# A change to a kernel

A Trainium2 kernel in Tile. Each change is traced through the code before it is run; then its result is given, and at the end why.

## The inputs

The reference program's inputs, by name, type and shape:

~~~text
L0_attn_x: float32 [4, 2048, 512]
L0_attn_mu_r: float32 [512]
L0_attn_mu_k: float32 [512]
L0_attn_mu_v: float32 [512]
L0_attn_wkv_w: float32 [512]
L0_attn_wkv_u: float32 [512]
L0_attn_Wr: float32 [512, 512]
L0_attn_Wk: float32 [512, 512]
L0_attn_Wv: float32 [512, 512]
L0_attn_Wo: float32 [512, 512]
L0_ffn_W1: float32 [2048, 512]
L0_ffn_W2: float32 [512, 2048]
L0_ffn_W3: float32 [2048, 512]
~~~

## The kernel

This version passes the check below.

~~~python
from contextlib import ExitStack
import concourse.bass as bass
import concourse.tile as tile
from concourse import mybir
from concourse.bass import ds, ts
from concourse._compat import with_exitstack
F32 = mybir.dt.float32
AF = mybir.ActivationFunctionType
ALU = mybir.AluOpType
PSUM = bass.MemoryType.PSUM
DRAM = bass.MemoryType.DRAM
P = 128
H = 512
TB = 2 * H
TP = TB // P
OFF = 4
EPS = 1e-5
PP0 = -1e38
class InOrder:
    def __init__(self, tc, engine):
        self.tc, self.engine = tc, engine
    def __getattr__(self, op):
        issue = getattr(self.engine, op)
        def ordered(*args, **kwargs):
            return self.tc.keep_in_program_order(issue(*args, **kwargs))
        return ordered
@with_exitstack
def tile_rwkv_attn_hadamard_ffn(
    ctx: ExitStack,
    tc: tile.TileContext,
    x: bass.AP,
    xT: bass.AP,
    vecs: bass.AP,
    wrT: bass.AP,
    wkT: bass.AP,
    wvT: bass.AP,
    woT: bass.AP,
    w1T: bass.AP,
    w2T: bass.AP,
    w3T: bass.AP,
    had: bass.AP,
    outT: bass.AP,
    n_batch: int,
):
    nc = tc.nc
    NT, C = x.shape
    F = w1T.shape[1]
    NB = C // P
    KH = NB // 2
    NF = F // P
    NR = (NF + NB) // 2
    n_blocks = NT // TB
    per_batch = n_blocks // n_batch
    pe, dve, act, pool, sp = (InOrder(tc, e) for e in (nc.tensor, nc.vector, nc.scalar, nc.gpsimd, nc.sync))
    const = ctx.enter_context(tc.tile_pool(name="const", bufs=1))
    ring_a = ctx.enter_context(tc.tile_pool(name="ring_a", bufs=3))
    ring_b = ctx.enter_context(tc.tile_pool(name="ring_b", bufs=2))
    small = ctx.enter_context(tc.tile_pool(name="small", bufs=2))
    ps = ctx.enter_context(tc.tile_pool(name="ps", bufs=1, space=PSUM))
    dram = ctx.enter_context(tc.tile_pool(name="dram", bufs=1, space=DRAM))
    up_w = dram.tile([NF, P, 7, KH, P], F32, name="up_w")
    fold_w = dram.tile([NF, P, C], F32, name="fold_w")
    down_w = dram.tile([P, NR, 7, KH, P], F32, name="down_w")
    stat_d = dram.tile([n_blocks, 2, TB], F32, name="stat_d")
    hid = const.tile([P, NF, TB], F32, name="hid")
    xnT = const.tile([P, NB, OFF + TB], F32, name="xnT")
    tf = const.tile([P, 4, KH, H], F32, name="tf")
    r_sb, k_sb, v_sb = (const.tile([P, NB, TB], F32, name=n) for n in ("r_sb", "k_sb", "v_sb"))
    sa, sb = (const.tile([P, OFF + TB], F32, name=n) for n in ("sa", "sb"))
    e1b, e1 = (const.tile([P, TB], F32, name=n) for n in ("e1b", "e1"))
    banks = [ps.tile([P, H], F32, name=f"bank{b}") for b in range(8)]
    turn = [0]
    def bank():
        turn[0] += 1
        return banks[(turn[0] - 1) % 8]
    x_tok = k_sb.rearrange("p b t -> p (b t)").rearrange("p (t c) -> p t c", c=C)
    spread = v_sb[:, 0:2, :]
    stage = [v_sb[:, 2 + s // 2, ts(s % 2, H)] for s in range(4)]
    u2_of = [e1b[:, ts(g, H)] for g in range(KH)]
    x22_of = [e1[:, ts(g, H)] for g in range(KH)]
    mix_of = {1: tf.rearrange("p f k t -> p (f k t)").rearrange("p (b t) -> p b t", t=TB)}
    mix_of[2], mix_of[0] = hid[:, NF // 2 : NF // 2 + NB, :], hid[:, NF // 2 + NB : NF, :]
    vec = const.tile([P, 5, NB], F32, name="vec")
    omm = const.tile([P, 3, NB], F32, name="omm")
    weff = const.tile([P, NB], F32, name="weff")
    had_sb = const.tile([P, P], F32, name="had_sb")
    neg_half = const.tile([P, TP], F32, name="neg_half")
    carry = const.tile([P, NB, 3], F32, name="carry")
    def load_tokens(i):
        sp.dma_start(out=x_tok, in_=x[ds(i * TB, TB), :].rearrange("(p t) c -> p t c", p=P))
    def load_channels(i):
        sp.dma_start(out=xnT[:, :, OFF : OFF + TB], in_=xT[:, ds(i * TB, TB)].rearrange("(b p) t -> p b t", p=P))
    def statistics(i):
        st = small.tile([P, TP, nc.vector.BN_STATS_DIM], F32, tag="st", name=f"st_{i}")
        mv = small.tile([P, TP, nc.vector.BN_AGGR_DIM], F32, tag="mv", name=f"mv_{i}")
        rs = small.tile([P, 2, TP], F32, tag="rs", name=f"rs_{i}")
        for t in range(TP):
            dve.bn_stats(out=st[:, t, :], in_=x_tok[:, t, :])
        for t in range(TP):
            dve.bn_aggr(out=mv[:, t, :], in_=st[:, t, :])
        dve.tensor_scalar(rs[:, 0, :], mv[:, :, 1], EPS, None, ALU.add)
        pool.tensor_tensor(rs[:, 0, :], rs[:, 0, :], neg_half, ALU.pow)
        dve.scalar_tensor_tensor(rs[:, 1, :], mv[:, :, 0], -1.0, rs[:, 0, :], ALU.mult, ALU.mult)
        sp.dma_start(out=stat_d[i].rearrange("s (p t) -> p s t", p=P), in_=rs)
        sp.dma_start(out=spread, in_=stat_d[i].unsqueeze(0).to_broadcast([P, 2, TB]))
    def token_before(i):
        if i % per_batch == 0:
            dve.memset(xnT[:, :, OFF - 1 : OFF], 0.0)
        else:
            dve.tensor_copy(xnT[:, :, OFF - 1 : OFF], xnT[:, :, OFF + TB - 1 : OFF + TB])
    def normalize():
        for b in range(NB):
            eng = dve if b < KH else pool
            for s, op in ((0, ALU.mult), (1, ALU.add)):
                xb = xnT[:, b, OFF : OFF + TB]
                eng.tensor_tensor(xb, xb, spread[:, s, :], op)
    def mixed(kind):
        m = mix_of[kind]
        for b in range(NB):
            act.activation(m[:, b, :], xnT[:, b, OFF - 1 : OFF - 1 + TB], AF.Copy, scale=omm[:, kind, b : b + 1])
            dve.scalar_tensor_tensor(
                m[:, b, :], xnT[:, b, OFF : OFF + TB], vec[:, kind, b : b + 1], m[:, b, :], ALU.mult, ALU.add
            )
    def load_square(i, kind):
        t = ring_b.tile([P, NB, C], F32, tag="b", name=f"w_{i}_{kind}")
        sp.dma_start(out=t, in_=(wrT, wkT, wvT)[kind].rearrange("(b p) h -> p b h", p=P))
        return t
    def projected(kind, w, h, half):
        pt = bank()
        for b in range(NB):
            pe.matmul(
                pt, lhsT=w[:, b, ts(h, P)], rhs=mix_of[kind][:, b, ts(half, H)], start=(b == 0), stop=(b == NB - 1)
            )
        dst = (r_sb, k_sb, v_sb)[kind][:, h, ts(half, H)]
        if kind == 0:
            act.activation(dst, pt, AF.Tanh, scale=0.5)
        else:
            act.copy(dst, pt)
    def wkv(h):
        w_h, u_h = weff[:, h : h + 1], vec[:, 4, h : h + 1]
        r, k, v = r_sb[:, h, :], k_sb[:, h, :], v_sb[:, h, :]
        a0, a1, b0, b1 = sa[:, OFF - 1 : OFF - 1 + TB], sa[:, OFF : OFF + TB], sb[:, OFF - 1 : OFF - 1 + TB], sb[:, OFF : OFF + TB]
        first_a, first_b, last_a, last_b = a0[:, 0:1], b0[:, 0:1], a1[:, TB - 1 : TB], b1[:, TB - 1 : TB]
        tt, stt, scan, copy = dve.tensor_tensor, dve.scalar_tensor_tensor, dve.tensor_tensor_scan, dve.tensor_copy
        cy = [carry[:, h, n : n + 1] for n in range(3)]
        def exp(t):
            act.activation(t, t, AF.Exp)
        copy(first_a, cy[0])
        scan(a1, w_h.to_broadcast([P, TB]), k, first_a, ALU.add, ALU.max)
        tt(b1, k, a1, ALU.subtract)
        yield
        stt(e1b, a0, w_h, a1, ALU.add, ALU.subtract)
        stt(e1, k, u_h, a0, ALU.add, ALU.max)
        stt(k, k, u_h, e1, ALU.add, ALU.subtract)
        tt(e1, a0, e1, ALU.subtract)
        copy(cy[0], last_a)
        yield
        exp(b1)
        exp(e1b)
        yield
        copy(first_a, cy[1])
        tt(a1, b1, v, ALU.mult)
        scan(a1, e1b, a1, first_a, ALU.mult, ALU.add)
        copy(cy[1], last_a)
        yield
        exp(k)
        exp(e1)
        yield
        copy(first_b, cy[2])
        scan(b1, e1b, b1, first_b, ALU.mult, ALU.add)
        copy(cy[2], last_b)
        tt(v, k, v, ALU.mult)
        yield
        num, den = e1, e1b
        tt(den, e1, b0, ALU.mult)
        tt(den, den, k, ALU.add)
        dve.reciprocal(den[:, 0:H], den[:, 0:H])
        yield
        dve.reciprocal(den[:, H:TB], den[:, H:TB])
        yield
        tt(num, e1, a0, ALU.mult)
        tt(num, num, v, ALU.add)
        stt(r, r, 1.0, num, ALU.add, ALU.mult)
        stt(r, r, 0.5, den, ALU.mult, ALU.mult)
        yield
    def half_of(kh, half):
        return xnT[:, kh * KH : (kh + 1) * KH, OFF + half * H : OFF + (half + 1) * H]
    b11, b12, b21, b22 = half_of(0, 0), half_of(0, 1), half_of(1, 0), half_of(1, 1)
    t1, t2, t3, t4 = (tf[:, n] for n in range(4))
    def token_forms():
        sub = ALU.subtract
        pool.tensor_tensor(t1, b12, b11, sub)
        pool.tensor_tensor(t2, b22, t1, sub)
        pool.tensor_tensor(t3, b22, b12, sub)
        pool.tensor_tensor(t4, b21, t2, sub)
    def seven_forms(t):
        sub = ALU.subtract
        pool.tensor_tensor(t[:, 4], t[:, 6], t[:, 3], ALU.add)
        pool.tensor_tensor(t[:, 5], t[:, 4], t[:, 0], sub)
        pool.tensor_tensor(t[:, 2], t[:, 1], t[:, 5], sub)
        pool.tensor_tensor(t[:, 6], t[:, 0], t[:, 6], sub)
    def load_forms(i, j):
        t = ring_a.tile([P, 7, KH, P], F32, tag="a", name=f"up_{i}_{j}")
        if i:
            sp.dma_start(out=t, in_=up_w[j])
            return t
        for n, w, kh in ((0, w1T, 0), (1, w1T, 1), (6, w3T, 0), (3, w3T, 1)):
            src = w[kh * KH * P : (kh + 1) * KH * P, ts(j, P)]
            sp.dma_start(out=t[:, n], in_=src.rearrange("(b p) h -> p b h", p=P))
        seven_forms(t)
        return t
    def up(i, j, w, tail, step):
        if i == 0:
            sp.dma_start(out=up_w[j], in_=w)
        def product(pt, form, right, start):
            for b in range(KH):
                pe.matmul(
                    pt, lhsT=w[:, form, b, :], rhs=right[:, b, :], start=start and b == 0, stop=b == KH - 1,
                    skip_group_check=True,
                )
        h0, h1 = hid[:, j, 0:H], hid[:, j, H:TB]
        s5 = small.tile([P, H], F32, tag="s5", name=f"s5_{i}_{j}")
        pa, pf, pb, pc, pd = (bank() for _ in range(5))
        product(pa, 0, b11, True)
        act.copy(pb, pa)
        product(pf, 4, t1, True)
        act.copy(s5, pf)
        product(pb, 5, t2, False)
        act.copy(pc, pb)
        for f in tail:
            f()
        product(pa, 1, b21, False)
        act.activation(h0, pa, AF.Tanh, scale=0.5)
        product(pb, 6, t3, False)
        act.copy(pd, pb)
        dve.scalar_tensor_tensor(h0, h0, 1.0, pa, ALU.add, ALU.mult)
        step()
        dve.tensor_tensor(pb, pb, s5, ALU.add)
        product(pc, 2, b22, False)
        dve.tensor_tensor(pc, pc, s5, ALU.add)
        product(pd, 3, t4, False)
        step()
        return (
            lambda: act.activation(h1, pc, AF.Tanh, scale=0.5),
            lambda: dve.tensor_tensor(h0, h0, pd, ALU.mult),
            lambda: dve.scalar_tensor_tensor(h1, h1, 1.0, pc, ALU.add, ALU.mult),
            lambda: dve.tensor_tensor(h1, h1, pb, ALU.mult),
        )
    Q = C // 2
    fold_area = hid[:, 3:8, :].rearrange("p a t -> p (a t)")[:, 0 : (NF + 2) * Q].rearrange("p (s q) -> p s q", q=Q)
    def fold_load(q):
        sp.dma_start(out=fold_area[:, 0:NF, :], in_=w2T[:, ts(q, Q)].rearrange("(j p) c -> p j c", p=P))
    def fold_butterflies():
        cur, spare = list(range(NF)), [NF, NF + 1]
        s = 1
        while s < NF:
            for a in range(NF):
                if a & s:
                    continue
                b = a | s
                d = spare.pop(0)
                xa, xb = fold_area[:, cur[a], :], fold_area[:, cur[b], :]
                dve.tensor_tensor(fold_area[:, d, :], xa, xb, ALU.subtract)
                dve.tensor_tensor(xa, xa, xb, ALU.add)
                spare.append(cur[b])
                cur[b] = d
            s *= 2
        return cur
    def fold_products(q, cur):
        for n in range(NF // 2 + 1):
            pair = fold_area[:, 2 * n : 2 * n + 2, :].rearrange("p s q -> p (s q)")
            pt = bank()
            pe.matmul(pt, lhsT=had_sb, rhs=pair, start=True, stop=True)
            act.mul(pair, pt, 0.5 / float(F) ** 0.5)
        for j in range(NF):
            sp.dma_start(out=fold_w[j, :, ts(q, Q)], in_=fold_area[:, cur[j], :])
    def down_forms(n):
        t = ring_b.tile([P, 8, KH, P], F32, tag="b", name=f"df_{n}")
        for kh in range(2):
            if n < NF // 2:
                src = fold_w[kh * (NF // 2) + n]
            else:
                src = woT[ts(kh * KH + n - NF // 2, P), :]
            src = src.rearrange("p (m g c) -> p m g c", m=2, c=P)
            for mh, form in ((0, (0, 1)[kh]), (1, (6, 3)[kh])):
                sp.dma_start(out=t[:, form], in_=src[:, mh])
        seven_forms(t)
        sp.dma_start(out=down_w[:, n], in_=t[:, 0:7])
    def load_down(i, form):
        t = ring_b.tile([P, NR, KH, P], F32, tag="b", name=f"dw_{i}_{form}")
        sp.dma_start(out=t, in_=down_w[:, :, form])
        return t
    def rows(kh, half):
        n = NF // 2
        pieces = [hid[:, kh * n + 2 * a : kh * n + 2 * a + 2, ts(half, H)] for a in range(n // 2)]
        return pieces + [r_sb[:, kh * KH : (kh + 1) * KH, ts(half, H)]]
    def down(i, w_first, between, w_after):
        y11, y12, y21, y22 = rows(0, 0), rows(0, 1), rows(1, 0), rows(1, 1)
        w = {0: w_first}
        order = (0, 1, 4, 2, 5, 6, 3)
        def product(form, pts, right, start, then):
            k = order.index(form)
            w[k + 1] = load_down(i, order[k + 1]) if k < 6 else w_after()
            for g in range(KH):
                for n in range(NR):
                    pe.matmul(
                        pts[g], lhsT=w[k][:, n, g, :], rhs=right[n // 2][:, n % 2, :],
                        start=start and n == 0, stop=n == NR - 1, skip_group_check=True,
                    )
                then(g)
        def difference(out, x0, x1):
            for o, p0, p1 in zip(out, x0, x1):
                dve.tensor_tensor(o, p0, p1, ALU.subtract)
        def at(mh, g, half):
            return ts(mh * KH + g, P), ds(i * TB + half * H, H)
        def residual(slot, mh, g, half):
            c, t = at(mh, g, half)
            sp.dma_start(out=slot, in_=xT[c, t])
        def store(slot, mh, g, half):
            c, t = at(mh, g, half)
            sp.dma_start(out=outT[c, t], in_=slot)
        add = dve.tensor_tensor
        pa, pb, pc = ([bank() for _ in range(KH)] for _ in range(3))
        s5 = [small.tile([P, H], F32, tag="s5", name=f"s5_{i}_d{g}") for g in range(KH)]
        for g in range(KH):
            residual(stage[g], 0, g, 0)
        product(0, pa, y11, True, lambda g: act.copy(pb[g], pa[g]))
        difference(y11, y12, y11)
        next(between)
        def c11(g):
            add(stage[g], pa[g], stage[g], ALU.add)
            store(stage[g], 0, g, 0)
            residual(stage[2 + g], 0, g, 1)
            residual(x22_of[g], 1, g, 1)
        product(1, pa, y21, False, c11)
        product(4, pc, y11, True, lambda g: act.copy(s5[g], pc[g]))
        difference(y12, y22, y12)
        for g in range(KH):
            add(x22_of[g], x22_of[g], s5[g], ALU.add)
        next(between)
        product(2, pc, y22, False, lambda g: None)
        difference(y22, y22, y11)
        def u2(g):
            act.copy(u2_of[g], pb[g])
        product(5, pb, y22, False, u2)
        difference(y21, y21, y22)
        for g in range(KH):
            add(u2_of[g], u2_of[g], stage[2 + g], ALU.add)
            add(stage[2 + g], pc[g], u2_of[g], ALU.add)
            store(stage[2 + g], 0, g, 1)
            residual(stage[g], 1, g, 0)
        next(between)
        def c22(g):
            add(x22_of[g], pb[g], x22_of[g], ALU.add)
            store(x22_of[g], 1, g, 1)
        product(6, pb, y12, False, c22)
        def c21(g):
            add(stage[g], pb[g], stage[g], ALU.add)
            store(stage[g], 1, g, 0)
        product(3, pb, y21, False, c21)
        return w[7]
    load_tokens(0)
    load_channels(0)
    sp.dma_start(out=vec, in_=vecs.rearrange("p (v c) -> p v c", v=5))
    sp.dma_start(out=had_sb, in_=had)
    w_next = load_square(0, 1)
    pool.memset(neg_half, -0.5)
    statistics(0)
    dve.tensor_scalar(omm, vec[:, 0:3, :], -1.0, 1.0, ALU.mult, ALU.add)
    act.activation(weff, vec[:, 3, :], AF.Exp)
    dve.tensor_scalar(weff, weff, -1.0, None, ALU.mult)
    token_before(0)
    normalize()
    mixed(1)
    fold_load(0)
    for i in range(n_blocks):
        last = i + 1 == n_blocks
        if i % per_batch == 0:
            dve.memset(carry[:, :, 0:1], PP0)
            dve.memset(carry[:, :, 1:3], 0.0)
        pieces = (None for h in range(NB) for _ in wkv(h))
        def step():
            next(pieces, None)
        if i == 0:
            mixed(2)
            mixed(0)
            folded = fold_butterflies()
        for kind, after in ((1, 2), (2, 0), (0, None)):
            w = w_next
            if after is not None:
                w_next = load_square(i, after)
                if i:
                    mixed(after)
            if kind == 2:
                token_forms()
            for n in range(2 * NB):
                projected(kind, w, n // 2, n % 2)
                if i and kind == 2 and n in (2, 5):
                    step()
                if i and kind == 0 and n in (1, 4, 7):
                    step()
                if i == 0 and kind == 0 and n == 3:
                    fold_products(0, folded)
        forms = [load_forms(i, 0), load_forms(i, 1)]
        tail = ()
        for j in range(NF):
            if j + 2 < NF:
                forms.append(load_forms(i, j + 2))
            if i == 0 and j == 0:
                fold_load(1)
                folded = fold_butterflies()
            if i == 0 and j == 2:
                for f in tail:
                    f()
                tail = ()
                fold_products(1, folded)
            if i == 0 and 3 <= j < 3 + NR:
                down_forms(j - 3)
            if j == NF - 2:
                w_next = load_down(i, 0)
            tail = up(i, j, forms[j], tail, step)
        for f in tail:
            f()
        for _ in pieces:
            pass
        def next_tokens():
            if not last:
                token_before(i + 1)
                load_channels(i + 1)
                statistics(i + 1)
            yield
            if not last:
                normalize()
            yield
            if not last:
                mixed(1)
            yield
        if not last:
            load_tokens(i + 1)
        w_next = down(i, w_next, next_tokens(), lambda: None if last else load_square(i + 1, 1))
def kernel(**inputs):
    import numpy as np
    import concourse.bacc as bacc
    from concourse.bass_utils import run_bass_kernel_spmd
    a = {n.split("_", 1)[1]: np.asarray(v) for n, v in inputs.items()}
    x = a["attn_x"]
    B, T, C = x.shape
    vecs = np.stack([a["attn_" + n] for n in ("mu_r", "mu_k", "mu_v", "wkv_w", "wkv_u")])
    vecs = vecs.reshape(5, C // P, P).transpose(2, 0, 1).reshape(P, 5 * (C // P))
    had = np.ones((1, 1), np.float32)
    while had.shape[0] < P:
        had = np.block([[had, had], [had, -had]])
    arrays = {
        "x": x.reshape(B * T, C),
        "xT": x.reshape(B * T, C).T,
        "vecs": vecs,
        "wrT": a["attn_Wr"].T,
        "wkT": a["attn_Wk"].T,
        "wvT": a["attn_Wv"].T,
        "woT": a["attn_Wo"].T,
        "w1T": a["ffn_W1"].T,
        "w2T": a["ffn_W2"].T,
        "w3T": a["ffn_W3"].T,
        "had": had,
    }
    arrays = {n: np.ascontiguousarray(v) for n, v in arrays.items()}
    nc = bacc.Bacc("TRN2", target_bir_lowering=False, num_devices=1)
    args = {
        n: nc.dram_tensor(n, v.shape, mybir.dt.from_np(v.dtype), kind="ExternalInput").ap() for n, v in arrays.items()
    }
    out = nc.dram_tensor("out", (C, B * T), F32, kind="ExternalOutput").ap()
    with tile.TileContext(nc) as tc:
        tile_rwkv_attn_hadamard_ffn(tc, **args, outT=out, n_batch=B)
    r = run_bass_kernel_spmd(nc, [arrays], core_ids=[0])
    return r.results[0]["out"].T.reshape(B, T, C)
~~~

## The check

Each version is built for the chip and then run in the instruction-level simulator with its race detector on. The run must end, and the outputs must be finite and agree with the reference within bounds. A version can fail by a data race, a semaphore race, a deadlock, NaN or inf, wrong values, a read of memory that it has not written, or a refusal by the build. The simulator fills memory that was never written with NaN and refuses most reads of bytes that still belong to an earlier tile. Tile gives a tile its slot at its first write; tiles of one tag take their slots in the order in which the code first writes them, while other ready work may be reordered; a deadlock over slots is found when the kernel is built.

## Change 1, to the kernel above

~~~diff
--- before.py
+++ after.py
@@ -31,20 +31,17 @@
     x: bass.AP,
     xT: bass.AP,
     vecs: bass.AP,
-    wrT: bass.AP,
-    wkT: bass.AP,
-    wvT: bass.AP,
-    woT: bass.AP,
-    w1T: bass.AP,
-    w2T: bass.AP,
-    w3T: bass.AP,
+    wrkv: bass.AP,
+    wup: bass.AP,
+    w2: bass.AP,
+    wo: bass.AP,
     had: bass.AP,
     outT: bass.AP,
     n_batch: int,
 ):
     nc = tc.nc
     NT, C = x.shape
-    F = w1T.shape[1]
+    F = wup.shape[0] * P
     NB = C // P
     KH = NB // 2
     NF = F // P
@@ -59,8 +56,7 @@
     ps = ctx.enter_context(tc.tile_pool(name="ps", bufs=1, space=PSUM))
     dram = ctx.enter_context(tc.tile_pool(name="dram", bufs=1, space=DRAM))
     up_w = dram.tile([NF, P, 7, KH, P], F32, name="up_w")
-    fold_w = dram.tile([NF, P, C], F32, name="fold_w")
-    down_w = dram.tile([P, NR, 7, KH, P], F32, name="down_w")
+    down_w = dram.tile([7, P, NR, KH, P], F32, name="down_w")
     stat_d = dram.tile([n_blocks, 2, TB], F32, name="stat_d")
     hid = const.tile([P, NF, TB], F32, name="hid")
     xnT = const.tile([P, NB, OFF + TB], F32, name="xnT")
@@ -79,51 +75,54 @@
     u2_of = [e1b[:, ts(g, H)] for g in range(KH)]
     x22_of = [e1[:, ts(g, H)] for g in range(KH)]
     mix_of = {1: tf.rearrange("p f k t -> p (f k t)").rearrange("p (b t) -> p b t", t=TB)}
-    mix_of[2], mix_of[0] = hid[:, NF // 2 : NF // 2 + NB, :], hid[:, NF // 2 + NB : NF, :]
+    mix_of[2], mix_of[0] = hid[:, 0:NB, :], hid[:, NB : 2 * NB, :]
     vec = const.tile([P, 5, NB], F32, name="vec")
     omm = const.tile([P, 3, NB], F32, name="omm")
     weff = const.tile([P, NB], F32, name="weff")
     had_sb = const.tile([P, P], F32, name="had_sb")
     neg_half = const.tile([P, TP], F32, name="neg_half")
     carry = const.tile([P, NB, 3], F32, name="carry")
-    def load_tokens(i):
-        sp.dma_start(out=x_tok, in_=x[ds(i * TB, TB), :].rearrange("(p t) c -> p t c", p=P))
-    def load_channels(i):
-        sp.dma_start(out=xnT[:, :, OFF : OFF + TB], in_=xT[:, ds(i * TB, TB)].rearrange("(b p) t -> p b t", p=P))
-    def statistics(i):
-        st = small.tile([P, TP, nc.vector.BN_STATS_DIM], F32, tag="st", name=f"st_{i}")
-        mv = small.tile([P, TP, nc.vector.BN_AGGR_DIM], F32, tag="mv", name=f"mv_{i}")
-        rs = small.tile([P, 2, TP], F32, tag="rs", name=f"rs_{i}")
-        for t in range(TP):
-            dve.bn_stats(out=st[:, t, :], in_=x_tok[:, t, :])
-        for t in range(TP):
+    def load_tokens(i, t0=0, n=TB):
+        dst = x_tok[:, t0 // P : (t0 + n) // P, :]
+        sp.dma_start(out=dst, in_=x[ds(i * TB + t0, n), :].rearrange("(p t) c -> p t c", p=P))
+    def load_channels(i, t0=0, n=TB):
+        dst = xnT[:, :, OFF + t0 : OFF + t0 + n]
+        sp.dma_start(out=dst, in_=xT[:, ds(i * TB + t0, n)].rearrange("(b p) t -> p b t", p=P))
+    def statistics(i, t0=0, n=TB):
+        m, key = n // P, f"{i}_{t0}"
+        st = small.tile([P, TP, nc.vector.BN_STATS_DIM], F32, tag="st", name=f"st_{key}")
+        mv = small.tile([P, TP, nc.vector.BN_AGGR_DIM], F32, tag="mv", name=f"mv_{key}")
+        rs = small.tile([P, 2, TP], F32, tag="rs", name=f"rs_{key}")
+        for t in range(m):
+            dve.bn_stats(out=st[:, t, :], in_=x_tok[:, t0 // P + t, :])
+        for t in range(m):
             dve.bn_aggr(out=mv[:, t, :], in_=st[:, t, :])
-        dve.tensor_scalar(rs[:, 0, :], mv[:, :, 1], EPS, None, ALU.add)
-        pool.tensor_tensor(rs[:, 0, :], rs[:, 0, :], neg_half, ALU.pow)
-        dve.scalar_tensor_tensor(rs[:, 1, :], mv[:, :, 0], -1.0, rs[:, 0, :], ALU.mult, ALU.mult)
-        sp.dma_start(out=stat_d[i].rearrange("s (p t) -> p s t", p=P), in_=rs)
-        sp.dma_start(out=spread, in_=stat_d[i].unsqueeze(0).to_broadcast([P, 2, TB]))
+        dve.tensor_scalar(rs[:, 0, 0:m], mv[:, 0:m, 1], EPS, None, ALU.add)
+        pool.tensor_tensor(rs[:, 0, 0:m], rs[:, 0, 0:m], neg_half[:, 0:m], ALU.pow)
+        dve.scalar_tensor_tensor(rs[:, 1, 0:m], mv[:, 0:m, 0], -1.0, rs[:, 0, 0:m], ALU.mult, ALU.mult)
+        far = stat_d[i, :, t0 : t0 + n]
+        sp.dma_start(out=far.rearrange("s (p t) -> p s t", p=P), in_=rs[:, :, 0:m])
+        sp.dma_start(out=spread[:, :, t0 : t0 + n], in_=far.unsqueeze(0).to_broadcast([P, 2, n]))
     def token_before(i):
         if i % per_batch == 0:
             dve.memset(xnT[:, :, OFF - 1 : OFF], 0.0)
         else:
             dve.tensor_copy(xnT[:, :, OFF - 1 : OFF], xnT[:, :, OFF + TB - 1 : OFF + TB])
-    def normalize():
+    def normalize(t0=0, n=TB):
         for b in range(NB):
             eng = dve if b < KH else pool
             for s, op in ((0, ALU.mult), (1, ALU.add)):
-                xb = xnT[:, b, OFF : OFF + TB]
-                eng.tensor_tensor(xb, xb, spread[:, s, :], op)
-    def mixed(kind):
-        m = mix_of[kind]
+                xb = xnT[:, b, OFF + t0 : OFF + t0 + n]
+                eng.tensor_tensor(xb, xb, spread[:, s, t0 : t0 + n], op)
+    def mixed(kind, t0=0, n=TB):
         for b in range(NB):
-            act.activation(m[:, b, :], xnT[:, b, OFF - 1 : OFF - 1 + TB], AF.Copy, scale=omm[:, kind, b : b + 1])
-            dve.scalar_tensor_tensor(
-                m[:, b, :], xnT[:, b, OFF : OFF + TB], vec[:, kind, b : b + 1], m[:, b, :], ALU.mult, ALU.add
-            )
+            m = mix_of[kind][:, b, t0 : t0 + n]
+            here, before = (xnT[:, b, OFF - d + t0 : OFF - d + t0 + n] for d in (0, 1))
+            act.activation(m, before, AF.Copy, scale=omm[:, kind, b : b + 1])
+            dve.scalar_tensor_tensor(m, here, vec[:, kind, b : b + 1], m, ALU.mult, ALU.add)
     def load_square(i, kind):
         t = ring_b.tile([P, NB, C], F32, tag="b", name=f"w_{i}_{kind}")
-        sp.dma_start(out=t, in_=(wrT, wkT, wvT)[kind].rearrange("(b p) h -> p b h", p=P))
+        sp.dma_start(out=t, in_=wrkv[kind])
         return t
     def projected(kind, w, h, half):
         pt = bank()
@@ -193,21 +192,21 @@
         pool.tensor_tensor(t2, b22, t1, sub)
         pool.tensor_tensor(t3, b22, b12, sub)
         pool.tensor_tensor(t4, b21, t2, sub)
-    def seven_forms(t):
+    def seven_forms(t, a11, a12, a22, a21):
         sub = ALU.subtract
-        pool.tensor_tensor(t[:, 4], t[:, 6], t[:, 3], ALU.add)
-        pool.tensor_tensor(t[:, 5], t[:, 4], t[:, 0], sub)
-        pool.tensor_tensor(t[:, 2], t[:, 1], t[:, 5], sub)
-        pool.tensor_tensor(t[:, 6], t[:, 0], t[:, 6], sub)
+        pool.tensor_tensor(t[1], a21, a22, ALU.add)
+        pool.tensor_tensor(t[2], t[1], a11, sub)
+        pool.tensor_tensor(t[3], a12, t[2], sub)
+        pool.tensor_tensor(t[0], a11, a21, sub)
+    def forms_in(t):
+        seven_forms([t[:, n] for n in range(3, 7)], *(t[:, n] for n in range(4)))
     def load_forms(i, j):
         t = ring_a.tile([P, 7, KH, P], F32, tag="a", name=f"up_{i}_{j}")
         if i:
             sp.dma_start(out=t, in_=up_w[j])
-            return t
-        for n, w, kh in ((0, w1T, 0), (1, w1T, 1), (6, w3T, 0), (3, w3T, 1)):
-            src = w[kh * KH * P : (kh + 1) * KH * P, ts(j, P)]
-            sp.dma_start(out=t[:, n], in_=src.rearrange("(b p) h -> p b h", p=P))
-        seven_forms(t)
+        else:
+            sp.dma_start(out=t[:, 0:4], in_=wup[j])
+            forms_in(t)
         return t
     def up(i, j, w, tail, step):
         if i == 0:
@@ -231,14 +230,14 @@
             f()
         product(pa, 1, b21, False)
         act.activation(h0, pa, AF.Tanh, scale=0.5)
-        product(pb, 6, t3, False)
+        product(pb, 3, t3, False)
         act.copy(pd, pb)
         dve.scalar_tensor_tensor(h0, h0, 1.0, pa, ALU.add, ALU.mult)
         step()
         dve.tensor_tensor(pb, pb, s5, ALU.add)
-        product(pc, 2, b22, False)
+        product(pc, 6, b22, False)
         dve.tensor_tensor(pc, pc, s5, ALU.add)
-        product(pd, 3, t4, False)
+        product(pd, 2, t4, False)
         step()
         return (
             lambda: act.activation(h1, pc, AF.Tanh, scale=0.5),
@@ -246,61 +245,64 @@
             lambda: dve.scalar_tensor_tensor(h1, h1, 1.0, pc, ALU.add, ALU.mult),
             lambda: dve.tensor_tensor(h1, h1, pb, ALU.mult),
         )
-    Q = C // 2
-    fold_area = hid[:, 3:8, :].rearrange("p a t -> p (a t)")[:, 0 : (NF + 2) * Q].rearrange("p (s q) -> p s q", q=Q)
-    def fold_load(q):
-        sp.dma_start(out=fold_area[:, 0:NF, :], in_=w2T[:, ts(q, Q)].rearrange("(j p) c -> p j c", p=P))
+    NP = NF // 2
+    fold = [hid[:, NP + n, :] for n in range(NP)]
+    def fold_load(n, m):
+        for a in range(n, m):
+            sp.dma_start(out=fold[a].rearrange("p (k c) -> p k c", c=C), in_=w2[:, a])
+    def fold_products(n, m):
+        for a in range(n, m):
+            for k in range(2):
+                part = fold[a][:, ts(k, C)]
+                pt = bank()
+                pe.matmul(pt, lhsT=had_sb, rhs=part, start=True, stop=True)
+                act.mul(part, pt, 0.5 / float(F) ** 0.5)
     def fold_butterflies():
-        cur, spare = list(range(NF)), [NF, NF + 1]
+        at, spare = list(fold), e1
         s = 1
-        while s < NF:
-            for a in range(NF):
+        while s < NP:
+            for a in range(NP):
                 if a & s:
                     continue
-                b = a | s
-                d = spare.pop(0)
-                xa, xb = fold_area[:, cur[a], :], fold_area[:, cur[b], :]
-                dve.tensor_tensor(fold_area[:, d, :], xa, xb, ALU.subtract)
+                xa, xb = at[a], at[a | s]
+                dve.tensor_tensor(spare, xa, xb, ALU.subtract)
                 dve.tensor_tensor(xa, xa, xb, ALU.add)
-                spare.append(cur[b])
-                cur[b] = d
+                at[a | s], spare = spare, xb
             s *= 2
-        return cur
-    def fold_products(q, cur):
-        for n in range(NF // 2 + 1):
-            pair = fold_area[:, 2 * n : 2 * n + 2, :].rearrange("p s q -> p (s q)")
-            pt = bank()
-            pe.matmul(pt, lhsT=had_sb, rhs=pair, start=True, stop=True)
-            act.mul(pair, pt, 0.5 / float(F) ** 0.5)
-        for j in range(NF):
-            sp.dma_start(out=fold_w[j, :, ts(q, Q)], in_=fold_area[:, cur[j], :])
-    def down_forms(n):
-        t = ring_b.tile([P, 8, KH, P], F32, tag="b", name=f"df_{n}")
-        for kh in range(2):
-            if n < NF // 2:
-                src = fold_w[kh * (NF // 2) + n]
-            else:
-                src = woT[ts(kh * KH + n - NF // 2, P), :]
-            src = src.rearrange("p (m g c) -> p m g c", m=2, c=P)
-            for mh, form in ((0, (0, 1)[kh]), (1, (6, 3)[kh])):
-                sp.dma_start(out=t[:, form], in_=src[:, mh])
-        seven_forms(t)
-        sp.dma_start(out=down_w[:, n], in_=t[:, 0:7])
+        for a in range(NP):
+            x0, x1 = at[a][:, 0:C], at[a][:, C : 2 * C]
+            dve.tensor_tensor(spare[:, 0:C], x0, x1, ALU.add)
+            dve.tensor_tensor(spare[:, C : 2 * C], x0, x1, ALU.subtract)
+            at[a], spare = spare, at[a]
+        return sorted(enumerate(at), key=lambda p: p[1] is not e1)
+    def down_forms(j, at):
+        n, a = at[j] if j < NP else (j, None)
+        t = ring_b.tile([P, 7, KH, P], F32, tag="b", name=f"df_{n}")
+        far = down_w[:, :, n].rearrange("f p k c -> p f k c")
+        if n < NP:
+            a = a.rearrange("p (k m g c) -> p k m g c", k=2, m=2, c=P)
+            seven_forms([t[:, f] for f in range(4)], a[:, 0, 0], a[:, 1, 0], a[:, 1, 1], a[:, 0, 1])
+            sp.dma_start(out=far[:, 0], in_=a[:, 0, 0])
+            sp.dma_start(out=far[:, 1:3], in_=a[:, 1])
+            sp.dma_start(out=far[:, 3:7], in_=t[:, 0:4])
+        else:
+            sp.dma_start(out=t[:, 0:4], in_=wo[n - NP])
+            forms_in(t)
+            sp.dma_start(out=far, in_=t)
     def load_down(i, form):
         t = ring_b.tile([P, NR, KH, P], F32, tag="b", name=f"dw_{i}_{form}")
-        sp.dma_start(out=t, in_=down_w[:, :, form])
+        sp.dma_start(out=t, in_=down_w[form])
         return t
     def rows(kh, half):
         n = NF // 2
         pieces = [hid[:, kh * n + 2 * a : kh * n + 2 * a + 2, ts(half, H)] for a in range(n // 2)]
         return pieces + [r_sb[:, kh * KH : (kh + 1) * KH, ts(half, H)]]
-    def down(i, w_first, between, w_after):
+    order = (0, 1, 4, 6, 5, 3, 2)
+    def down(i, w, between, w_after):
         y11, y12, y21, y22 = rows(0, 0), rows(0, 1), rows(1, 0), rows(1, 1)
-        w = {0: w_first}
-        order = (0, 1, 4, 2, 5, 6, 3)
-        def product(form, pts, right, start, then):
-            k = order.index(form)
-            w[k + 1] = load_down(i, order[k + 1]) if k < 6 else w_after()
+        def product(k, pts, right, start, then):
+            if k:
+                w.append(load_down(i, order[k + 1]) if k < 6 else w_after())
             for g in range(KH):
                 for n in range(NR):
                     pe.matmul(
@@ -333,16 +335,16 @@
             residual(stage[2 + g], 0, g, 1)
             residual(x22_of[g], 1, g, 1)
         product(1, pa, y21, False, c11)
-        product(4, pc, y11, True, lambda g: act.copy(s5[g], pc[g]))
+        product(2, pc, y11, True, lambda g: act.copy(s5[g], pc[g]))
         difference(y12, y22, y12)
         for g in range(KH):
             add(x22_of[g], x22_of[g], s5[g], ALU.add)
         next(between)
-        product(2, pc, y22, False, lambda g: None)
+        product(3, pc, y22, False, lambda g: None)
         difference(y22, y22, y11)
         def u2(g):
             act.copy(u2_of[g], pb[g])
-        product(5, pb, y22, False, u2)
+        product(4, pb, y22, False, u2)
         difference(y21, y21, y22)
         for g in range(KH):
             add(u2_of[g], u2_of[g], stage[2 + g], ALU.add)
@@ -353,26 +355,34 @@
         def c22(g):
             add(x22_of[g], pb[g], x22_of[g], ALU.add)
             store(x22_of[g], 1, g, 1)
-        product(6, pb, y12, False, c22)
+        product(5, pb, y12, False, c22)
         def c21(g):
             add(stage[g], pb[g], stage[g], ALU.add)
             store(stage[g], 1, g, 0)
-        product(3, pb, y21, False, c21)
+        product(6, pb, y21, False, c21)
         return w[7]
-    load_tokens(0)
-    load_channels(0)
+    load_tokens(0, 0, H)
+    sp.dma_start(out=had_sb, in_=had)
+    fold_load(0, 2)
+    load_channels(0, 0, H)
     sp.dma_start(out=vec, in_=vecs.rearrange("p (v c) -> p v c", v=5))
-    sp.dma_start(out=had_sb, in_=had)
+    load_tokens(0, H, H)
     w_next = load_square(0, 1)
     pool.memset(neg_half, -0.5)
-    statistics(0)
+    fold_products(0, 2)
+    statistics(0, 0, H)
+    load_channels(0, H, H)
     dve.tensor_scalar(omm, vec[:, 0:3, :], -1.0, 1.0, ALU.mult, ALU.add)
     act.activation(weff, vec[:, 3, :], AF.Exp)
+    token_before(0)
+    fold_load(2, 4)
+    statistics(0, H, H)
     dve.tensor_scalar(weff, weff, -1.0, None, ALU.mult)
-    token_before(0)
-    normalize()
-    mixed(1)
-    fold_load(0)
+    normalize(0, H)
+    mixed(1, 0, H)
+    fold_products(2, 4)
+    normalize(H, H)
+    mixed(1, H, H)
     for i in range(n_blocks):
         last = i + 1 == n_blocks
         if i % per_batch == 0:
@@ -381,43 +391,36 @@
         pieces = (None for h in range(NB) for _ in wkv(h))
         def step():
             next(pieces, None)
-        if i == 0:
-            mixed(2)
-            mixed(0)
-            folded = fold_butterflies()
         for kind, after in ((1, 2), (2, 0), (0, None)):
             w = w_next
             if after is not None:
                 w_next = load_square(i, after)
-                if i:
-                    mixed(after)
+                mixed(after)
             if kind == 2:
                 token_forms()
+                if i == 0:
+                    fold_load(4, NP)
             for n in range(2 * NB):
-                projected(kind, w, n // 2, n % 2)
+                if i == 0 and kind == 1:
+                    projected(kind, w, n % NB, n // NB)
+                else:
+                    projected(kind, w, n // 2, n % 2)
                 if i and kind == 2 and n in (2, 5):
                     step()
                 if i and kind == 0 and n in (1, 4, 7):
                     step()
-                if i == 0 and kind == 0 and n == 3:
-                    fold_products(0, folded)
-        forms = [load_forms(i, 0), load_forms(i, 1)]
+                if i == 0 and kind == 2 and n == 2:
+                    fold_products(4, NP)
+                    folded = fold_butterflies()
+        forms, w_down = [load_forms(i, 0), load_forms(i, 1)], []
         tail = ()
         for j in range(NF):
+            if i == 0 and j < NR:
+                down_forms(j, folded)
             if j + 2 < NF:
                 forms.append(load_forms(i, j + 2))
-            if i == 0 and j == 0:
-                fold_load(1)
-                folded = fold_butterflies()
-            if i == 0 and j == 2:
-                for f in tail:
-                    f()
-                tail = ()
-                fold_products(1, folded)
-            if i == 0 and 3 <= j < 3 + NR:
-                down_forms(j - 3)
-            if j == NF - 2:
-                w_next = load_down(i, 0)
+            if j >= NF - 2:
+                w_down.append(load_down(i, order[j - NF + 2]))
             tail = up(i, j, forms[j], tail, step)
         for f in tail:
             f()
@@ -437,7 +440,7 @@
             yield
         if not last:
             load_tokens(i + 1)
-        w_next = down(i, w_next, next_tokens(), lambda: None if last else load_square(i + 1, 1))
+        w_next = down(i, w_down, next_tokens(), lambda: None if last else load_square(i + 1, 1))
 def kernel(**inputs):
     import numpy as np
     import concourse.bacc as bacc
@@ -450,17 +453,24 @@
     had = np.ones((1, 1), np.float32)
     while had.shape[0] < P:
         had = np.block([[had, had], [had, -had]])
+    F, KH = a["ffn_W1"].shape[0], C // P // 2
+    def square(w):
+        return w.T.reshape(C // P, P, C).transpose(1, 0, 2)
+    def parts(w_t):
+        return w_t.reshape(2, KH, P, -1)
+    w1, w3 = (parts(a["ffn_" + n].T).reshape(2, KH, P, F // P, P) for n in ("W1", "W3"))
+    wup = np.stack([w1[0], w1[1], w3[1], w3[0]]).transpose(3, 2, 0, 1, 4)
+    w2 = a["ffn_W2"].T.reshape(2, F // P // 2, P, C).transpose(2, 1, 0, 3)
+    wo = parts(a["attn_Wo"].T).reshape(2, KH, P, 2, KH, P)
+    wo = np.stack([wo[0, :, :, 0], wo[1, :, :, 0], wo[1, :, :, 1], wo[0, :, :, 1]]).transpose(1, 2, 0, 3, 4)
     arrays = {
         "x": x.reshape(B * T, C),
         "xT": x.reshape(B * T, C).T,
         "vecs": vecs,
-        "wrT": a["attn_Wr"].T,
-        "wkT": a["attn_Wk"].T,
-        "wvT": a["attn_Wv"].T,
-        "woT": a["attn_Wo"].T,
-        "w1T": a["ffn_W1"].T,
-        "w2T": a["ffn_W2"].T,
-        "w3T": a["ffn_W3"].T,
+        "wrkv": np.stack([square(a["attn_" + n]) for n in ("Wr", "Wk", "Wv")]),
+        "wup": wup,
+        "w2": w2,
+        "wo": wo,
         "had": had,
     }
     arrays = {n: np.ascontiguousarray(v) for n, v in arrays.items()}
~~~

### Trace

**Step 1. The diff in order.**
- Signature and host: seven weight arrays become `wrkv`, `wup`, `w2`, `wo`; `F = wup.shape[0] * P`.
- `fold_w` goes; `down_w` becomes `[7, P, NR, KH, P]`.
- `mix_of[2]`, `mix_of[0]` move to `hid[:, 0:NB]`, `hid[:, NB:2*NB]`.
- `load_tokens`, `load_channels`, `statistics`, `normalize`, `mixed` take `t0, n`.
- `seven_forms` takes named parts and forms are renumbered; `forms_in` is new; `up` uses 3, 6, 2.
- The fold uses `hid[:, NP+n, :]`, products before butterflies, `e1` as spare.
- `down_forms` reads the fold from SBUF (tag "b").
- `down` takes a list `w`; `order` is renumbered and two tiles are preloaded.
- The prologue is split into halves; the i == 0 extras in the loop move.

**Step 2. Sizes.** The old `pair` and the new `ts(k, C)` fit C = 512: NB = 4, KH = 2. The old `mix_of[0]` needs NF - 12 = 4, so NF = 16, NP = 8, NR = 10, TB = 1024 = 2C. A fold slot holds exactly two C-wide rows.

**Step 3. Host layouts.** `square` gives [P, NB, C] with row b*128+p, as the old rearrange did. `wup` has stack axes [4, KH, P, NF, P], and transpose (3,2,0,1,4) gives [NF, P, 4, KH, P]; `wup[j]` matches `t[:, 0:4]`. `w2` reshapes to (2, 8, P, C), then [P, 8, 2, C]; `w2[:, a]` is [P, 2, C], half k holding block j = 8k + a. `wo` ends as [KH, P, 4, KH, P], parts (kh0,mh0), (kh1,mh0), (kh1,mh1), (kh0,mh1). Every dictionary key has its parameter.

**Step 4. Are the forms the same?** Old: 0 = a11, 1 = a12, 6 = a21, 3 = a22; then 4 = a21+a22, 5 = 4-a11, 2 = a12-5, 6 = a11-a21. New parts sit at 0, 1, 2 (a22), 3 (a21), and outputs go to 3..6: 4 = sum, 5 = sum-a11, 6 = a12-form 5, 3 = a11-a21, written last over a21 after its other reader. The map is 2→6, 3→2, 6→3. In `up`, t3 takes 3, b22 takes 6, t4 takes 2. The old order (0,1,4,2,5,6,3) maps to (0,1,4,6,5,3,2), the new tuple.

**Step 5. Do half-block statistics index the right tokens?** For t0 = 512, m = 4: `x_tok[:, 4:8]` gets rows 512 + 4p + t, `bn_stats` reads `t0 // P + t` = 4..7, and `far` puts column t of partition p at 512 + 4p + t. `spread` receives the same range. Only `rs[:, :, 0:m]` is stored, all of it written. `mixed(1, 0, H)` reads xnT columns 3..514 for `before`: column 3 comes from `token_before(0)`, the rest from `normalize(0, H)`. `mixed(1, H, H)` starts `before` at column OFF+511, normalized in the first half. `here` has d = 0, `before` d = 1. Each index agrees.

**Step 6. Writers in the prologue.** `had_sb`, `neg_half`, `vec`, `omm` are all written in code before use; fold slots 0-1 load before `fold_products(0, 2)`, 2-3 before (2, 4), 4-7 at kind 2 before n == 2. Engines differ, and Tile adds the semaphores for these tracked tiles.

**Step 7. Does the fold commute?** The Hadamard over p acts on partitions and the butterflies on slots, so the order is free. All eight slots are scaled once: 0-1, 2-3, 4-7. Stages s = 1, 2, 4 cover the bits of a; the last loop covers k by sum and difference of halves. Slots by hand: after s = 1, at[1] = e1, at[3] = f1, at[5] = f3, at[7] = f5, spare f7. After s = 2, at[2] = f7, at[3] = f2, at[6] = f1, at[7] = f6, spare f5. After s = 4, at[4] = f5, at[5] = f4, at[6] = f3, at[7] = f1, spare f6. Last loop: at[0] = f6, at[1] = f0, at[2] = e1, at[3] = f7, then f2, f5, f4, f3. No spare is overwritten while live: each is the `xb` just consumed, or the slot just read.

**Step 8. Is e1 or hid overwritten before `down_forms` reads it?** `sorted(..., key=lambda p: p[1] is not e1)` puts (2, e1) first. `down_forms(0)` precedes `up(0)`, which holds the first `step()` for i = 0, so wkv writes e1 later and waits on those reads. Slots f* are hid 8..15, consumed at j = 1..7; `up` first writes hid 8 at j = 8. mix_of[2] and mix_of[0] lie in hid 0..7, and all their projections precede `up(0)`. No overlap is left.

**Step 9. `down_forms` data.** `a` is [P, k, m, g, c]; arguments a[0,0], a[1,0], a[1,1], a[0,1] are a11, a12, a22, a21. `far[:, 0]` gets a11, `far[:, 1:3]` gets a12, a22, `far[:, 3:7]` gets the four computed forms. For n = 8, 9 the whole `t` goes out. n over j is 2,0,1,3..7,8,9, so every column of `down_w` is written by j = 9; `load_down` first runs at j = 14. GPSIMD operands are all SBUF.

**Step 10. Slots of tag "b", two buffers.** w_0_1, w_0_2, w_0_0, ten df, dw, dw. `df` first takes w_0_2's slot, whose matmuls come earlier; the next takes w_0_0's. Each df is stored before the second df after it. Two dw tiles at j = 14, 15 fill both slots. `product(0)` loads nothing; at k = 1, w[2] takes w[0]'s slot after its matmuls; at k = 6, w[7] takes w[5]'s. No first write precedes the last access of its slot's old tile. `ring_a`: load_forms(3) at j = 1 follows `up(0)`. No cycle appears on the in-order queues.

**Step 11. PSUM.** `up` starts pb, pc and pd from copies and adds with start=False. The Trainium skill's PSUM page says ScalarE writes leave the written bits alone, so an earlier matmul must have set them. Four early products and eight kind-1 projections, each 512 columns by 128 partitions, cover all eight banks before `up(0)`. The old tail flush at j == 2 is gone with its fold products: consecutive `up` calls take five banks each, so the next one's reach t+5..t+9, leaving t+2, t+3, t+4 to the pending tail. `down_forms` takes no bank.

**Step 12. Space.** The largest "b" tile stays 10 x 2 x 128 floats, and SBUF does not grow.

**Step 13. Weighing.** No fault was found. The riskiest new access is the read of e1 as a fold slot, closed by the sort that puts it in `down_forms(0)`, ahead of the first `step()`. A builder rule over the strided `far` stores is a small remaining doubt. The forecast is a pass.

Verdict before the run: it passes the check (chance of passing: 88 in 100).

### Result

The version passed the check.

## Why change 1 passed

A near version produced NaN or inf:

~~~text
NonfiniteError: unnamed has 422 nonfinite elements, 0.6439208984375%
~~~

From that version to this one:

~~~diff
--- before.py
+++ after.py
@@ -275,10 +275,11 @@
             dve.tensor_tensor(spare[:, C : 2 * C], x0, x1, ALU.subtract)
             at[a], spare = spare, at[a]
-        return at
-    def down_forms(n, at):
+        return sorted(enumerate(at), key=lambda p: p[1] is not e1)
+    def down_forms(j, at):
+        n, a = at[j] if j < NP else (j, None)
         t = ring_b.tile([P, 7, KH, P], F32, tag="b", name=f"df_{n}")
         far = down_w[:, :, n].rearrange("f p k c -> p f k c")
         if n < NP:
-            a = at[n].rearrange("p (k m g c) -> p k m g c", k=2, m=2, c=P)
+            a = a.rearrange("p (k m g c) -> p k m g c", k=2, m=2, c=P)
             seven_forms([t[:, f] for f in range(4)], a[:, 0, 0], a[:, 1, 0], a[:, 1, 1], a[:, 0, 1])
             sp.dma_start(out=far[:, 0], in_=a[:, 0, 0])
~~~

The weak point is `e1`, which is both the butterflies' `spare` and a wkv scratch tile. By hand, `fold_butterflies` ends with `at[2]` in `e1` and the other seven blocks in `hid` 8 to 15. In the first block wkv begins inside `up(0)`, which calls `step()` twice. The second piece writes `e1`: `stt(e1, k, u_h, a0, ALU.add, ALU.max)`, then `tt(e1, a0, e1, ALU.subtract)`.

The sort key `p[1] is not e1` puts that block first, so `down_forms(0, folded)` reads it before `up(0)`. Tile then makes the later write wait, since it tracks dependences in the order of the code.

The near version returned `at` and used `at[n]`, so block 2 was read at j == 2, after four steps. By then column 0 of `e1` is `PP0` minus the maximum, about -1e38 in every partition, and `exp(e1)` comes only in the fifth piece. Such weights went into `down_w`. Overflow to inf and inf minus inf in the down products likely give the `422 nonfinite elements`; the message names no instruction. The deciding rule is Tile's: tracked order is program order, so a late read correctly gets the newer bytes and raises no race.

The trace in hindsight. The forecast was right. Step 8 decided it: it asked whether `e1` is overwritten before `down_forms` reads it and closed this with the sort, which the near version lacked, and the first `step()`. Step 7's slot walk recounts correctly, including `at[2]` in `e1`. Step 11 is false in "Four early products": `fold_products(0, 2)` and `fold_products(2, 4)` give eight before the loop. Coverage of all eight banks still holds, since the eight kind-1 projections alone supply it. Step 13's doubt about the strided `far` stores is settled for build and simulator; a chip was not run.

To carry over. When a fold borrows a scratch tile as its spare slot, trace which result ends there and check that every read of it stands in the code before the first later write by the tile's other user.
